# A change to a kernel

A Trainium2 kernel in raw Bass for eight cores. Each change is traced through the code before it is run; then its result is given, and at the end why.

## The inputs

From the reference program:

~~~python
kernel_name = 'mk_adj_preln_d1_adj_r2_b5b278'
_drawn_inputs = setup_inputs
def setup_inputs(seed: int=0):
    np.random.seed(seed)
    _w = jnp.asarray
    def _rec_inputs():
        import jax
        import jax.numpy as jnp
        _gk = jax.random.key(seed)
        x = -0.0001538 + 1 * jax.random.normal(jax.random.fold_in(_gk, 1), (8, 1024, 384), jnp.float32)
        _a = jax.random.bernoulli(jax.random.fold_in(_gk, 2), 0.00195312, (8, 1024, 1024))
        _af = _a.astype(jnp.float32)
        _af = _af * jax.random.uniform(jax.random.fold_in(_gk, 3), (8, 1024, 1024), jnp.float32, 0.05, 0.999992)
        adj = _af
        return (x, adj)
    x, adj = _rec_inputs()
    def _L0_gnn_setup():
        import jax, jax.numpy as jnp
        import numpy as np
        B, N, D, H = (8, 512, 384, 12)
        HD = D // H
        def _split_heads(x):
            b, n, _ = x.shape
            return x.reshape(b, n, H, HD).transpose(0, 2, 1, 3)
        key = jax.random.key(seed)
        ks = jax.random.split(key, 10)
        input_graph = jax.random.normal(ks[0], (B, N, D), dtype=jnp.float32)
        u = jax.random.uniform(ks[1], (B, N, N), dtype=jnp.float32)
        keep = jax.random.uniform(ks[2], (B, N, N)) < 0.15
        adj = jnp.where(keep, u, 0.0)
        s = 1.0 / np.sqrt(D)
        Wq = jax.random.normal(ks[3], (D, D), dtype=jnp.float32) * s
        bq = jnp.zeros((D,), dtype=jnp.float32)
        Wk = jax.random.normal(ks[4], (D, D), dtype=jnp.float32) * s
        bk = jnp.zeros((D,), dtype=jnp.float32)
        Wv = jax.random.normal(ks[5], (D, D), dtype=jnp.float32) * s
        bv = jnp.zeros((D,), dtype=jnp.float32)
        beta = jnp.asarray(0.1, dtype=jnp.float32)
        return {'input_graph': input_graph, 'adj': adj, 'Wq': Wq, 'bq': bq, 'Wk': Wk, 'bk': bk, 'Wv': Wv, 'bv': bv, 'beta': beta}
    _L0_gnn_all = _L0_gnn_setup()
    _L0_gnn_in = {k: v for k, v in _L0_gnn_all.items() if k in ('Wq', 'bq', 'Wk', 'bk', 'Wv', 'bv', 'beta')}
    del _L0_gnn_all
    return {'x': x, 'adj': adj, 'L0_gnn_Wq': _L0_gnn_in['Wq'], 'L0_gnn_bq': _L0_gnn_in['bq'], 'L0_gnn_Wk': _L0_gnn_in['Wk'], 'L0_gnn_bk': _L0_gnn_in['bk'], 'L0_gnn_Wv': _L0_gnn_in['Wv'], 'L0_gnn_bv': _L0_gnn_in['bv'], 'L0_gnn_beta': _L0_gnn_in['beta']}
def setup_inputs(seed=0):
    import zlib
    import numpy as np
    out = dict(_drawn_inputs(seed))
    spreads = {'L0_gnn_bq': (0.0, 0.776), 'L0_gnn_bk': (0.0, 0.8), 'L0_gnn_bv': (0.0, 0.1)}
    factors = {}
    for name, (base, spread) in spreads.items():
        noise = np.random.default_rng([zlib.crc32(name.encode()), seed]).standard_normal(out[name].shape)
        drawn = base * np.exp(spread * noise) if base else spread * noise
        out[name] = jnp.asarray(drawn.astype(out[name].dtype))
    for name, factor in factors.items():
        out[name] = (out[name] * factor).astype(out[name].dtype)
    return out
~~~

## The kernel

This version passes the check below.

~~~python
import math
from contextlib import ExitStack
import concourse.bass as bass
from concourse import mybir
B, N, D, H = 8, 1024, 384, 12
HD = D // H
P = 128
NT = N // P
KC = D // P
GH = P // HD
NG = H // GH
CW = 512
NHALF = N // CW
TPH = CW // P
EPS = 1e-5
SCALE = 1.0 / math.sqrt(HD)
MASKED = 9.0e15
BIG = 3.0e38
TERMS = ((0, 0), (1, 0), (0, 1))
SK = len(TERMS) * HD
PAIR = 2
PAIRS = NT // PAIR
S_SLOTS = 2
P_SLOTS = 4
T_SLOTS = 2 * GH
UNITS = H * NT
PAIR_UNITS = PAIR * H
GROUP_UNITS = PAIR * GH
GROUPS = UNITS // GROUP_UNITS
BLOCKS = 2 * KC * NHALF
K_BLOCKS = KC * NHALF
INVERT_AT, WEIGH_AT, MOVE_AT, TURN_AT, DIVIDE_AT = 3, 2, 10, 11, 13
STEPS = UNITS + DIVIDE_AT
K0, K1, Q0, Q1 = range(4)
BLOCK_ORDER = ((K0, 0), (Q0, 0), (K0, 1), (K1, 0), (Q0, 1), (K1, 1), (K0, 2), (K1, 2), (Q0, 2),
               (Q1, 0), (Q1, 1), (Q1, 2))
FIRST_OF_HALF1 = BLOCK_ORDER.index((K1, 0))
TURN_DURING = BLOCK_ORDER.index((K0, 1))
W_PIECES = ((0, 1), (1, KC))
ADD_FROM = (0, 1, 2, 4, 5, GROUPS - 1)
WEIGH_TOGETHER = 2
LATE_V = 2
EARLY_BLOCKS = BLOCKS - KC
LATE_BLOCKS_FROM = 1
STD_TILES = ((0, 2), (2, TPH), (TPH, NT))
WARM_UP = 12
WARM_AFTER = (0, 4, 0, 1)
X_TILES = ((0, 1), (1, 2), (2, 3), (3, TPH), (TPH, 6), (6, NT))
DMA = 16
STACKED = DMA * len(TERMS)
DVE_HALVES = 3
DVE_MASKS = 2
def piece(c):
    return 0 if c == 0 else 1
def unit(u):
    pair, r = divmod(u, PAIR_UNITS)
    return PAIR * pair + r % PAIR, r // PAIR, r % PAIR
def gnn_layer_kernel(nc, x, adj, Wq, bq, Wk, bk, Wv, bv, beta, out):
    fp32, f32r = mybir.dt.float32, mybir.dt.float32r
    ALU, ACT = mybir.AluOpType, mybir.ActivationFunctionType
    x_t = x.rearrange("(t p) d -> p t d", p=P)
    ctx = ExitStack()
    with ctx:
        def sb(name, shape, where=ctx):
            return where.enter_context(nc.sbuf_tensor(name, shape, fp32))
        def bank(name, banks=1):
            return ctx.enter_context(nc.psum_tensor(name, [P, banks, CW], fp32))
        def sem(name):
            return ctx.enter_context(nc.semaphore(name))
        ident = sb("ident", [P, P])
        b_k, nbq = (sb(n, [P, KC]) for n in ("b_k", "nbq"))
        b_rows = sb("b_rows", [2 * KC, P])
        b_v = sb("b_v", [P, D])
        nbeta = sb("nbeta", [P, 1])
        stats = sb("stats", [P, NT, 6])
        mv = sb("mv", [P, NT, 2])
        veps, rstd, expo = (sb(n, [P, NT]) for n in ("veps", "rstd", "expo"))
        v = sb("v", [P, NT, D])
        adj_t = sb("adj_t", [P, N])
        mask = [sb(f"mask{i}", [P, N]) for i in range(2 * PAIR)]
        adj_early = mask[DVE_MASKS:2 * DVE_MASKS]
        nmax = [sb(f"nmax{i}", [P, PAIR, H]) for i in range(2)]
        rsum = [sb(f"rsum{i}", [P, PAIR, H]) for i in range(2)]
        rinv = [sb(f"rinv{i}", [P, PAIR, GH]) for i in range(2)]
        oT = [sb(f"oT{i}", [P, PAIR, P]) for i in range(2)]
        o_sb = [sb(f"o_sb{i}", [P, PAIR, P]) for i in range(2)]
        x_res = sb("x_res", [P, PAIR, D])
        xb = sb("xb", [P, NT, D])
        ks = sb("ks", [SK, H, N])
        with ExitStack() as early:
            w_raw = [sb(f"w_raw{i}", [P, KC, D], early) for i in range(3)]
        qs = sb("qs", [SK, H, CW])
        with ExitStack() as early:
            wk = sb("wk", [P, 2, KC, D], early)
            k_stage = [sb("k_stage0", [P, 2, N], early)]
            hT0 = sb("hT0", [P, 2, KC, TPH, P], early)
            wv = sb("wv", [P, 2, KC, D], early)
            k_stage += [sb("k_stage1", [P, 2, N], early)]
            sb("unused", [P, CW], early)
            hT1 = sb("hT1", [P, 2, KC, TPH, P], early)
            wq = sb("wq", [P, 2, KC, D], early)
            k_stage += [sb("k_stage2", [P, 2, N], early)]
        q_stage = xb[:].rearrange("p t d -> p (t d)").rearrange("p (c s n) -> p c s n", s=2, c=KC)
        with ExitStack() as units:
            prob = [sb(f"prob{i}", [P, N], units) for i in range(P_SLOTS)]
            pT = [sb(f"pT{i}", [P, NT, PAIR, P], units) for i in range(T_SLOTS)]
        pT = pT[:4] + pT[-1:] + pT[4:-1]
        def stage(s, c, part):
            return k_stage[c][:, part, CW * s:CW * (s + 1)] if s < Q0 else q_stage[:, c, part]
        def h_half(part, i, half):
            return (hT0, hT1)[half][:, part, i]
        def h_tile(part, t):
            return (hT0, hT1)[t // TPH][:, part, :, t % TPH]
        ps_s = bank("ps_s", 2 * S_SLOTS)
        ps_t = [bank(f"ps_t{i}") for i in range(2)]
        ps_o = [bank(f"ps_o{i}") for i in range(2)]
        ps_h = (*ps_t, *ps_o)
        ps_v = ps_o
        def kq_bank(m):
            return ps_s[:, m % 4] if m < EARLY_BLOCKS else ps_o[m % 2][:, 0]
        x_ld = [sem(f"x_ld{i}") for i in range(len(X_TILES))]
        wk_ld, wq_ld = ([sem(f"{n}_ld{i}") for i in range(len(W_PIECES))] for n in ("wk", "wq"))
        wv_ld = sem("wv_ld")
        b_ld, bv_ld, beta_ld = sem("b_ld"), sem("bv_ld"), sem("beta_ld")
        b_mm, b_moved = sem("b_mm"), sem("b_moved")
        c_set = sem("c_set")
        c_neg = sem("c_neg")
        bn_done = sem("bn_done")
        mv_done = sem("mv_done")
        ve_done = sem("ve_done")
        rstd_done = sem("rstd_done")
        xn_done = sem("xn_done")
        ht_mm = sem("ht_mm")
        h_hi, h_lo = sem("h_hi"), sem("h_lo")
        wk_hi, wk_lo = sem("wk_hi"), sem("wk_lo")
        wq_hi, wq_lo = sem("wq_hi"), sem("wq_lo")
        wv_hi, wv_lo = sem("wv_hi"), sem("wv_lo")
        kq_mm = sem("kq_mm")
        kq_hi, kq_lo = sem("kq_hi"), sem("kq_lo")
        st_k = [[sem(f"st_k{c}{j}") for j in range(GH)] for c in range(KC)]
        st_q0 = [[sem(f"st_q0{c}{j}") for j in range(GH)] for c in range(KC)]
        st_q1 = [sem(f"st_q1{j}") for j in range(GH)]
        v_mm, v_ev = sem("v_mm"), sem("v_ev")
        v_copied, v_biased = sem("v_copied"), sem("v_biased")
        kq_full, late_lo = sem("kq_full"), sem("late_lo")
        adj_early_ld, adj_ld = sem("adj_early_ld"), sem("adj_ld")
        m_set = sem("m_set")
        m_part = sem("m_part")
        m_done = sem("m_done")
        qk_done = sem("qk_done")
        max_done = sem("max_done")
        exp_done = sem("exp_done")
        t_done = [sem(f"t_done{i}") for i in range(2)]
        pt_moved = [sem(f"pt_moved{i}") for i in range(2)]
        pv_done = sem("pv_done")
        o_moved = sem("o_moved")
        ot_done = sem("ot_done")
        ri_done = sem("ri_done")
        o_done = sem("o_done")
        res_done = sem("res_done")
        last_res_done = sem("last_res_done")
        xr_ld = sem("xr_ld")
        out_st = sem("out_st")
        def due(step, after):
            n, r = divmod(step - after + 1, GROUP_UNITS)
            return n - 1 if r == 0 and 1 <= n <= GROUPS else None
        def late_term(step):
            i, n = divmod(step - LATE_BLOCKS_FROM, len(TERMS))
            return (EARLY_BLOCKS + i, n) if 0 <= i < BLOCKS - EARLY_BLOCKS else None
        def late_block(step):
            term = late_term(step - 1)
            return term[0] if term is not None and term[1] == len(TERMS) - 1 else None
        def moves_half0(u):
            return "act" if u == UNITS - 1 else "dve"
        def moves_half1(u):
            return "act" if u < UNITS - DVE_HALVES else "dve"
        block = ctx.enter_context(nc.Block())
        def stack_q0(queue, c, j):
            for g, (_, b) in enumerate(TERMS):
                queue.dma_start(qs[HD * g:HD * (g + 1), GH * c + j, :],
                                stage(Q0, c, b)[HD * j:HD * (j + 1)]).then_inc(st_q0[c][j], DMA)
        @block.sync
        def _(sp):
            def load_x(i):
                tiles = slice(*X_TILES[i])
                sp.dma_start(xb[:, tiles, :], x_t[:, tiles, :]).then_inc(x_ld[i], DMA)
            def load_w(i, src, ld, n):
                cols = slice(P * W_PIECES[n][0], P * W_PIECES[n][1])
                sp.dma_start(w_raw[i][:, :, cols], src.rearrange("(c p) n -> p c n", p=P)[:, :, cols]).then_inc(ld, DMA)
            for i in range(4):
                load_x(i)
            load_w(0, Wk, wk_ld[0], 0)
            load_w(1, Wq, wq_ld[0], 0)
            for i, src in enumerate((bk, bq)):
                sp.dma_start(b_rows[KC * i:KC * (i + 1), :], src.rearrange("(c p) -> c p", p=P)).then_inc(b_ld, DMA)
            load_x(4)
            load_x(5)
            load_w(0, Wk, wk_ld[1], 1)
            load_w(1, Wq, wq_ld[1], 1)
            sp.dma_start(w_raw[2][:], Wv.rearrange("(c p) n -> p c n", p=P)).then_inc(wv_ld, DMA)
            sp.dma_start(nbeta[:], beta.rearrange("(o n) -> o n", o=1).to_broadcast([P, 1])).then_inc(beta_ld, DMA)
            for t in range(DVE_MASKS):
                sp.dma_start(adj_early[t][:], adj[P * t:P * (t + 1), :]).then_inc(adj_early_ld, DMA)
            sp.dma_start(b_v[:], bv.rearrange("(o n) -> o n", o=1).to_broadcast([P, D])).then_inc(bv_ld, DMA)
            def stack_k(c, j):
                for g, (a, _) in enumerate(TERMS):
                    sp.dma_start(ks[HD * g:HD * (g + 1), GH * c + j, :],
                                 k_stage[c][HD * j:HD * (j + 1), a]).then_inc(st_k[c][j], DMA)
            for c in range(KC):
                sp.wait_ge(kq_lo, BLOCK_ORDER.index((K1, c)) + 1)
                for j in range(GH):
                    stack_k(c, j)
            sp.wait_ge(kq_lo, BLOCK_ORDER.index((Q0, KC - 1)) + 1)
            for j in range(GH):
                stack_q0(sp, KC - 1, j)
            def stack_q1(j):
                for g, (_, b) in enumerate(TERMS):
                    sp.dma_start(qs[HD * g:HD * (g + 1), j::GH, :],
                                 q_stage[HD * j:HD * (j + 1), :, b]).then_inc(st_q1[j], DMA)
            def rows(a, pair):
                return a[PAIR * P * pair:PAIR * P * (pair + 1), :].rearrange("(s p) d -> p s d", p=P)
            for pair in range(PAIRS):
                if pair >= 1:
                    sp.wait_ge(out_st, DMA * pair)
                sp.dma_start(x_res[:], rows(x, pair)).then_inc(xr_ld, DMA)
                if pair == 1:
                    for j in range(GH):
                        sp.wait_ge(qk_done, PAIR_UNITS * pair + PAIR * (H - GH + j + 1))
                        if j == 0:
                            sp.wait_ge(late_lo, KC)
                        stack_q1(j)
                if pair == PAIRS - 1:
                    sp.wait_ge(res_done, GROUPS - 1)
                    sp.dma_start(rows(out, pair)[:, :, 0:D - P], x_res[:, :, 0:D - P]).then_inc(out_st, DMA)
                    sp.wait_ge(last_res_done, 1)
                    sp.dma_start(rows(out, pair)[:, :, D - P:D], x_res[:, :, D - P:D]).then_inc(out_st, DMA)
                else:
                    sp.wait_ge(res_done, NG * (pair + 1))
                    sp.dma_start(rows(out, pair), x_res[:]).then_inc(out_st, DMA)
            sp.wait_ge(out_st, DMA * (PAIRS + 1))
        @block.gpsimd
        def _(pool):
            nc.gpsimd.memset(ident[:], 0.0).then_inc(c_set, 1)
            nc.gpsimd.memset(expo[:], -0.5).then_inc(c_set, 1)
            pool.wait_ge(c_set, 2)
            nc.gpsimd.affine_select(out=ident[:], in_=ident[:], compare_op=ALU.not_equal, fill=1.0, base=0,
                                    pattern=[[-1, P]], channel_multiplier=1).then_inc(c_set, 1)
            def load_adj(t):
                pool.dma_start(adj_t[:], adj[P * t:P * (t + 1), :]).then_inc(adj_ld, DMA)
            def invert_std(i):
                part = slice(*STD_TILES[i])
                pool.wait_ge(ve_done, i + 1)
                nc.gpsimd.tensor_tensor(rstd[:, part], veps[:, part], expo[:, part], ALU.pow).then_inc(rstd_done, 1)
            invert_std(0)
            invert_std(1)
            for c in range(KC):
                if c == 1:
                    invert_std(2)
                pool.wait_ge(wk_hi, piece(c) + 1)
                cols = slice(P * c, P * (c + 1))
                nc.gpsimd.tensor_tensor(wk[:, 1, :, cols].bitcast(f32r), w_raw[0][:, :, cols], wk[:, 0, :, cols],
                                        ALU.subtract).then_inc(wk_lo, 1)
            load_adj(DVE_MASKS)
            for c in range(KC - 1):
                pool.wait_ge(kq_lo, BLOCK_ORDER.index((Q0, c)) + 1)
                if c == 0:
                    pool.wait_ge(wk_lo, KC)
                    pool.wait_ge(wq_lo, len(W_PIECES))
                else:
                    pool.wait_ge(wv_lo, 1)
                for j in range(GH):
                    stack_q0(pool, c, j)
            def add_x(n):
                pair, g = divmod(n, NG)
                pool.wait_ge(o_done, n + 1)
                pool.wait_ge(xr_ld, DMA * (pair + 1))
                cols = x_res[:, :, P * g:P * (g + 1)]
                nc.gpsimd.tensor_tensor(cols, o_sb[n % 2][:], cols, ALU.add).then_inc(res_done, 1)
            def finish_late():
                pool.wait_ge(bv_ld, DMA)
                for t in range(NT - LATE_V, NT):
                    pool.wait_ge(v_copied, t - (NT - LATE_V) + 1)
                    nc.gpsimd.tensor_tensor(v[:, t, :], v[:, t, :], b_v[:], ALU.add).then_inc(v_biased, 1)
                for m in range(EARLY_BLOCKS, BLOCKS):
                    s, c = BLOCK_ORDER[m]
                    pool.wait_ge(kq_full, m - EARLY_BLOCKS + 1)
                    low = stage(s, c, 1)
                    nc.gpsimd.tensor_tensor(low.bitcast(f32r), low, stage(s, c, 0), ALU.subtract).then_inc(late_lo, 1)
            pool.wait_ge(m_done, DVE_MASKS)
            for t in range(DVE_MASKS, NT):
                m = mask[t % (2 * PAIR)]
                pool.wait_ge(adj_ld, DMA * (t - DVE_MASKS + 1))
                if t >= 2 * PAIR:
                    pool.wait_ge(max_done, PAIR_UNITS * (t // PAIR - 1))
                nc.gpsimd.tensor_scalar(m[:], adj_t[:], 0.0, MASKED, ALU.is_le, ALU.mult).then_inc(m_part, 1)
                nc.gpsimd.tensor_scalar(adj_t[:], adj_t[:], nbeta[:, 0:1], None, ALU.mult).then_inc(m_part, 1)
                pool.wait_ge(m_part, 2 * (t - DVE_MASKS) + 2)
                nc.gpsimd.tensor_tensor(m[:], m[:], adj_t[:], ALU.add).then_inc(m_done, 1)
                if t + 1 < NT:
                    pool.wait_ge(m_done, t + 1)
                    load_adj(t + 1)
                if t == DVE_MASKS:
                    finish_late()
                if t + 1 >= 2 * PAIR:
                    for n in range(ADD_FROM[t + 1 - 2 * PAIR], ADD_FROM[t + 2 - 2 * PAIR]):
                        add_x(n)
        @block.scalar
        def _(act):
            def split_wk(n):
                cols = slice(P * W_PIECES[n][0], P * W_PIECES[n][1])
                act.wait_ge(wk_ld[n], DMA)
                nc.scalar.copy(wk[:, 0, :, cols].bitcast(f32r), w_raw[0][:, :, cols]).then_inc(wk_hi, 1)
            def split_wq(n):
                cols = slice(P * W_PIECES[n][0], P * W_PIECES[n][1])
                act.wait_ge(wq_ld[n], DMA)
                nc.scalar.activation(wq[:, 0, :, cols].bitcast(f32r), w_raw[1][:, :, cols], ACT.Copy,
                                     scale=-SCALE).then_inc(wq_hi, 1)
            def split_h(t):
                act.wait_ge(ht_mm, t + 1)
                nc.scalar.activation(h_tile(0, t).bitcast(f32r),
                                     ps_h[t % 4][:, 0, 0:D].rearrange("p (c n) -> p c n", c=KC),
                                     ACT.Relu).then_inc(h_hi, 1)
            def stage_high(m):
                s, c = BLOCK_ORDER[m]
                act.wait_ge(kq_mm, m + 1)
                if m == 0:
                    act.wait_ge(b_moved, 2)
                if s == Q1:
                    for j in range(GH):
                        act.wait_ge(st_q0[c][j], STACKED)
                nc.scalar.activation(stage(s, c, 0).bitcast(f32r), kq_bank(m), ACT.Identity,
                                     bias=(b_k if s < Q0 else nbq)[:, c:c + 1]).then_inc(kq_hi, 1)
            split_h(0)
            split_h(1)
            split_wk(0)
            split_h(2)
            split_h(3)
            split_wq(0)
            split_wk(1)
            stage_high(0)
            split_wq(1)
            stage_high(1)
            for t in range(TPH, NT):
                split_h(t)
            stage_high(2)
            act.wait_ge(wv_ld, DMA)
            nc.scalar.copy(wv[:, 0].bitcast(f32r), w_raw[2][:]).then_inc(wv_hi, 1)
            for m in range(3, EARLY_BLOCKS):
                stage_high(m)
            def stage_full(m):
                s, c = BLOCK_ORDER[m]
                nc.scalar.activation(stage(s, c, 1), kq_bank(m), ACT.Identity,
                                     bias=nbq[:, c:c + 1]).then_inc(kq_full, 1)
            def copy_v(t):
                act.wait_ge(v_mm, t + 1)
                nc.scalar.copy(v[:, t, :], ps_v[t % 2][:, 0, 0:D]).then_inc(v_copied, 1)
            def exponentials(u):
                t, h, s = unit(u)
                pair = t // PAIR
                act.wait_ge(max_done, u + 1)
                if u % PAIR_UNITS == 0 and pair >= 2:
                    act.wait_ge(ri_done, NG * (pair - 1))
                p = prob[u % P_SLOTS]
                nc.scalar.activation(p[:], p[:], ACT.Exp, bias=nmax[pair % 2][:, s, h:h + 1], scale=-1.0,
                                     accum_out=rsum[pair % 2][:, s, h:h + 1]).then_inc(exp_done, 1)
            def move_pt(u, half):
                act.wait_ge(t_done[half], u + 1)
                if u >= 2 * GROUP_UNITS:
                    act.wait_ge(pv_done, u // GROUP_UNITS - 1)
                if u in (4, 8):
                    for j in range(GH):
                        act.wait_ge(st_k[u // 4][j], STACKED)
                nc.scalar.copy(pT[u // PAIR % T_SLOTS][:, TPH * half:TPH * (half + 1), u % PAIR],
                               ps_t[half][:, 0].rearrange("p (k n) -> p k n", k=TPH)).then_inc(pt_moved[half], 1)
            def move_o(n):
                act.wait_ge(pv_done, n + 1)
                if n >= 2:
                    act.wait_ge(ot_done, n - 1)
                nc.scalar.copy(oT[n % 2][:], ps_o[n % 2][:, 0, 0:PAIR * P].rearrange("p (s n) -> p s n", s=PAIR)).then_inc(o_moved, 1)
            for step in range(STEPS):
                if step < UNITS:
                    exponentials(step)
                n = due(step, MOVE_AT)
                if n is not None:
                    move_o(n)
                if 0 <= step - 2 < UNITS and moves_half1(step - 2) == "act":
                    move_pt(step - 2, 1)
                if 0 <= step - 1 < UNITS and moves_half0(step - 1) == "act":
                    move_pt(step - 1, 0)
                if step < LATE_V:
                    copy_v(NT - LATE_V + step)
                m = late_block(step)
                if m is not None:
                    stage_high(m)
                    stage_full(m)
        @block.vector
        def _(dve):
            def statistics(t):
                for i, (first, _) in enumerate(X_TILES):
                    if t == first:
                        dve.wait_ge(x_ld[i], DMA)
                nc.vector.bn_stats(stats[:, t, :], xb[:, t, :]).then_inc(bn_done, 1)
            def moments(i):
                tiles, part = range(*STD_TILES[i]), slice(*STD_TILES[i])
                for t in tiles:
                    dve.wait_ge(bn_done, t + 1)
                    nc.vector.bn_aggr(mv[:, t, :], stats[:, t, :]).then_inc(mv_done, 1)
                dve.wait_ge(mv_done, part.stop)
                nc.vector.tensor_scalar(veps[:, part], mv[:, part, 1], EPS, None, ALU.add).then_inc(ve_done, 1)
            def normalise(t):
                for i, (first, _) in enumerate(STD_TILES):
                    if t == first:
                        dve.wait_ge(rstd_done, i + 1)
                nc.vector.tensor_scalar(xb[:, t, :], xb[:, t, :], mv[:, t, 0:1], rstd[:, t:t + 1],
                                        ALU.subtract, ALU.mult).then_inc(xn_done, 1)
            def split_h(t):
                dve.wait_ge(h_hi, t + 1)
                nc.vector.scalar_tensor_tensor(h_tile(1, t).bitcast(f32r),
                                               ps_h[t % 4][:, 0, 0:D].rearrange("p (c n) -> p c n", c=KC), 0.0,
                                               h_tile(0, t), ALU.max, ALU.subtract).then_inc(h_lo, 1)
            def stage_low(m):
                s, c = BLOCK_ORDER[m]
                dve.wait_ge(kq_hi, m + 1)
                nc.vector.scalar_tensor_tensor(stage(s, c, 1).bitcast(f32r), kq_bank(m),
                                               (b_k if s < Q0 else nbq)[:, c:c + 1], stage(s, c, 0),
                                               ALU.add, ALU.subtract).then_inc(kq_lo, 1)
            def split_wq(n):
                cols = slice(P * W_PIECES[n][0], P * W_PIECES[n][1])
                dve.wait_ge(wq_hi, n + 1)
                nc.vector.scalar_tensor_tensor(wq[:, 1, :, cols].bitcast(f32r), w_raw[1][:, :, cols], -SCALE,
                                               wq[:, 0, :, cols], ALU.mult, ALU.subtract).then_inc(wq_lo, 1)
            def move_v(t):
                dve.wait_ge(v_mm, t + 1)
                nc.vector.tensor_tensor(v[:, t, :], ps_v[t % 2][:, 0, 0:D], b_v[:], ALU.add).then_inc(v_ev, 1)
            def make_mask(t):
                if t == 0:
                    dve.wait_ge(adj_early_ld, DMA * DVE_MASKS)
                nc.vector.tensor_scalar(mask[t][:], adj_early[t][:], 0.0, MASKED, ALU.is_le, ALU.mult).then_inc(m_set, 1)
                dve.wait_ge(m_set, t + 1)
                nc.vector.scalar_tensor_tensor(mask[t][:], adj_early[t][:], nbeta[:, 0:1], mask[t][:],
                                               ALU.mult, ALU.add).then_inc(m_done, 1)
            for i in range(2):
                for t in range(*STD_TILES[i]):
                    statistics(t)
                moments(i)
                if i == 0:
                    normalise(0)
                    normalise(1)
            split_h(0)
            split_h(1)
            normalise(2)
            normalise(3)
            statistics(4)
            statistics(5)
            split_h(2)
            split_h(3)
            statistics(6)
            statistics(7)
            moments(2)
            split_wq(0)
            dve.wait_ge(b_mm, 1)
            nc.vector.tensor_copy(b_k[:], ps_s[:, 3, 0:KC]).then_inc(b_moved, 1)
            nc.vector.tensor_scalar(nbq[:], ps_s[:, 3, KC:2 * KC], -SCALE, None, ALU.mult).then_inc(b_moved, 1)
            for t in range(TPH, NT):
                normalise(t)
            stage_low(0)
            split_wq(1)
            stage_low(1)
            for t in range(TPH, NT):
                split_h(t)
            stage_low(2)
            dve.wait_ge(wv_hi, 1)
            nc.vector.tensor_tensor(wv[:, 1].bitcast(f32r), w_raw[2][:], wv[:, 0], ALU.subtract).then_inc(wv_lo, 1)
            stage_low(3)
            dve.wait_ge(beta_ld, DMA)
            nc.vector.tensor_scalar(nbeta[:], nbeta[:], -1.0, None, ALU.mult).then_inc(c_neg, 1)
            dve.wait_ge(c_neg, 1)
            for m in range(4, EARLY_BLOCKS):
                stage_low(m)
                if m - 4 < DVE_MASKS:
                    make_mask(m - 4)
            dve.wait_ge(bv_ld, DMA)
            for t in range(NT - LATE_V):
                move_v(t)
            def masked_max(u):
                t, h, s = unit(u)
                dve.wait_ge(qk_done, u + 1)
                if u >= P_SLOTS:
                    dve.wait_ge(t_done[1], u - P_SLOTS + 1)
                if h == 0:
                    dve.wait_ge(m_done, t + 1)
                b = 2 * (u % S_SLOTS)
                nc.vector.tensor_tensor_reduce(
                    out=prob[u % P_SLOTS][:], in0=ps_s[:, b:b + 2, :],
                    in1=mask[t % (2 * PAIR)][:].rearrange("p (a n) -> p a n", a=2), scale=1.0, scalar=BIG,
                    op0=ALU.add, op1=ALU.min, accum_out=nmax[t // PAIR % 2][:, s, h:h + 1]).then_inc(max_done, 1)
            def move_pt(u, half):
                dve.wait_ge(t_done[half], u + 1)
                if u >= 2 * GROUP_UNITS:
                    dve.wait_ge(pv_done, u // GROUP_UNITS - 1)
                if u in (4, 8):
                    for j in range(GH):
                        dve.wait_ge(st_k[u // 4][j], STACKED)
                nc.vector.tensor_copy(pT[u // PAIR % T_SLOTS][:, TPH * half:TPH * (half + 1), u % PAIR],
                                      ps_t[half][:, 0].rearrange("p (k n) -> p k n", k=TPH)).then_inc(pt_moved[half], 1)
            def invert_sums(n):
                pair, g = divmod(n, NG)
                dve.wait_ge(exp_done, GROUP_UNITS * (n + 1))
                if n >= 2:
                    dve.wait_ge(o_done, n - 1)
                nc.vector.reciprocal(rinv[n % 2][:], rsum[pair % 2][:, :, GH * g:GH * (g + 1)]).then_inc(ri_done, 1)
            def divide(n):
                dve.wait_ge(ri_done, n + 1)
                dve.wait_ge(ot_done, n + 1)
                if n >= 2:
                    dve.wait_ge(res_done, n - 1)
                nc.vector.tensor_tensor(o_sb[n % 2][:].rearrange("p s (h d) -> p (s h) d", h=GH),
                                        ps_o[n % 2][:, 0, 0:PAIR * P].rearrange("p (h d) -> p h d", d=HD),
                                        rinv[n % 2][:].rearrange("p s h -> p (s h)").unsqueeze(2).to_broadcast([P, PAIR * GH, HD]),
                                        ALU.mult).then_inc(o_done, 1)
            def add_x(n):
                pair, g = divmod(n, NG)
                dve.wait_ge(o_done, n + 1)
                dve.wait_ge(xr_ld, DMA * (pair + 1))
                cols = x_res[:, :, P * g:P * (g + 1)]
                nc.vector.tensor_tensor(cols, o_sb[n % 2][:], cols, ALU.add).then_inc(last_res_done, 1)
            for step in range(STEPS):
                if step < UNITS:
                    masked_max(step)
                u = step - 2
                if 0 <= u < UNITS and moves_half0(u) == "dve":
                    move_pt(u, 0)
                if 0 <= u < UNITS and moves_half1(u) == "dve":
                    move_pt(u, 1)
                n = due(step, INVERT_AT)
                if n is not None:
                    invert_sums(n)
                n = due(step, DIVIDE_AT)
                if n is not None:
                    divide(n)
                    if n == GROUPS - 1:
                        add_x(n)
        @block.tensor
        def _(pe):
            pe.wait_ge(c_set, 3)
            def warm(times):
                for _ in range(times):
                    nc.tensor.matmul(ps_s[:, 0, 0:P], ident[:], ident[:], start=True, stop=True)
            def turn_h(t):
                pe.wait_ge(xn_done, t + 1)
                if t >= 4:
                    pe.wait_ge(h_lo, t - 3)
                for c in range(KC):
                    last = nc.tensor.transpose(ps_h[t % 4][:, 0, P * c:P * (c + 1)],
                                               xb[:, t, P * c:P * (c + 1)], ident[:])
                last.then_inc(ht_mm, 1)
            def project_kq(m, n):
                s, c = BLOCK_ORDER[m]
                half, w = s % 2, (wk if s < Q0 else wq)
                a, b = TERMS[n]
                if n == 0:
                    if m == EARLY_BLOCKS:
                        pe.wait_ge(v_copied, LATE_V)
                    elif m == BLOCKS - 1:
                        pe.wait_ge(kq_full, 1)
                    elif 4 <= m < EARLY_BLOCKS:
                        pe.wait_ge(kq_lo, m - 3)
                    if m == 3:
                        pe.wait_ge(b_moved, 2)
                if m in (0, FIRST_OF_HALF1):
                    pe.wait_ge(h_lo if b else h_hi, TPH * (half + 1))
                if s == K0:
                    pe.wait_ge(wk_lo if a else wk_hi, c + 1 if a else piece(c) + 1)
                if s == Q0:
                    pe.wait_ge(wq_lo if a else wq_hi, piece(c) + 1)
                for i in range(KC):
                    last = nc.tensor.matmul(kq_bank(m), w[:, a, i, P * c:P * (c + 1)].bitcast(f32r),
                                            h_half(b, i, half).bitcast(f32r),
                                            start=(n == i == 0), stop=(n == len(TERMS) - 1 and i == KC - 1))
                if n == len(TERMS) - 1:
                    last.then_inc(kq_mm, 1)
            def turn_biases():
                pe.wait_ge(b_ld, 2 * DMA)
                nc.tensor.transpose(ps_s[:, 3, 0:2 * KC], b_rows[:], ident[0:2 * KC, 0:2 * KC]).then_inc(b_mm, 1)
            def project_v(t):
                if t == 0:
                    pe.wait_ge(wv_lo, 1)
                if t >= 2:
                    pe.wait_ge(v_ev, t - 1)
                for n, (a, b) in enumerate(TERMS):
                    for i in range(KC):
                        last = nc.tensor.matmul(ps_v[t % 2][:, 0, 0:D], h_tile(a, t)[:, i].bitcast(f32r),
                                                wv[:, b, i].bitcast(f32r),
                                                start=(n == i == 0), stop=(n == len(TERMS) - 1 and i == KC - 1))
                last.then_inc(v_mm, 1)
            def scores(u):
                t, h, s = unit(u)
                if u == 0:
                    for j in range(GH):
                        pe.wait_ge(st_k[0][j], STACKED)
                if t == 0:
                    pe.wait_ge(st_k[h // GH][h % GH], STACKED)
                    pe.wait_ge(st_q0[h // GH][h % GH], STACKED)
                if t == TPH and h < GH:
                    pe.wait_ge(st_q1[h], STACKED)
                if u == 0:
                    pe.wait_ge(kq_lo, EARLY_BLOCKS)
                if u >= S_SLOTS:
                    pe.wait_ge(max_done, u - S_SLOTS + 1)
                for k in range(NHALF):
                    last = nc.tensor.matmul(ps_s[:, 2 * (u % S_SLOTS) + k],
                                            qs[:, h, P * (t % TPH):P * (t % TPH + 1)].bitcast(f32r),
                                            ks[:, h, CW * k:CW * (k + 1)].bitcast(f32r), start=True, stop=True)
                last.then_inc(qk_done, 1)
            def turn_probs(u, half):
                if half == 0:
                    pe.wait_ge(exp_done, u + 1)
                if u >= 1:
                    pe.wait_ge(pt_moved[half], u)
                for k in range(TPH):
                    cols = slice(CW * half + P * k, CW * half + P * (k + 1))
                    last = nc.tensor.transpose(ps_t[half][:, 0, P * k:P * (k + 1)], prob[u % P_SLOTS][:, cols], ident[:])
                last.then_inc(t_done[half], 1)
            def weigh_values(n, k):
                g = n % NG
                if k == 0:
                    pe.wait_ge(pt_moved[0], GROUP_UNITS * (n + 1))
                    if n >= 2:
                        pe.wait_ge(o_done, n - 1)
                    else:
                        pe.wait_ge(kq_full, 2 + n)
                    if n == 0:
                        pe.wait_ge(v_ev, NT - LATE_V)
                        pe.wait_ge(v_biased, LATE_V)
                if k == TPH:
                    pe.wait_ge(pt_moved[1], GROUP_UNITS * (n + 1))
                for j in range(GH):
                    h = GH * g + j
                    last = nc.tensor.matmul(ps_o[n % 2][HD * j:HD * (j + 1), 0, 0:PAIR * P], v[:, k, HD * h:HD * (h + 1)],
                                            pT[(GH * n + j) % T_SLOTS][:, k], start=(k == 0), stop=(k == NT - 1))
                if k == NT - 1:
                    last.then_inc(pv_done, 1)
            def turn_output(n):
                pe.wait_ge(o_moved, n + 1)
                for s in range(PAIR):
                    last = nc.tensor.transpose(ps_o[n % 2][:, 0, P * s:P * (s + 1)], oT[n % 2][:, s], ident[:])
                last.then_inc(ot_done, 1)
            warm(WARM_UP)
            for t in range(TPH):
                turn_h(t)
                warm(WARM_AFTER[t])
            for m in range(EARLY_BLOCKS):
                for n in range(len(TERMS)):
                    project_kq(m, n)
                    if m == 0 and n == len(TERMS) - 1:
                        turn_biases()
                    if m == TURN_DURING and n < 2:
                        for t in (TPH + 2 * n, TPH + 2 * n + 1):
                            turn_h(t)
            for t in range(NT - LATE_V - 1):
                project_v(t)
            scores(0)
            project_v(NT - LATE_V - 1)
            scores(1)
            project_v(NT - LATE_V)
            for step in range(STEPS):
                if step + S_SLOTS < UNITS:
                    scores(step + S_SLOTS)
                if step == 0:
                    project_v(NT - 1)
                u = step - 1
                if 0 <= u < UNITS:
                    turn_probs(u, 0)
                n, k = divmod(step - WEIGH_AT - GROUP_UNITS + 1, NT)
                if 0 <= n < GROUPS and (k + 1) % WEIGH_TOGETHER == 0:
                    for together in range(k + 1 - WEIGH_TOGETHER, k + 1):
                        weigh_values(n, together)
                if 0 <= u < UNITS:
                    turn_probs(u, 1)
                term = late_term(step)
                if term is not None:
                    project_kq(*term)
                n = due(step, TURN_AT)
                if n is not None:
                    turn_output(n)
BATCHED = ("x", "adj")
SHARED = ("L0_gnn_Wq", "L0_gnn_bq", "L0_gnn_Wk", "L0_gnn_bk", "L0_gnn_Wv", "L0_gnn_bv", "L0_gnn_beta")
def kernel(**inputs):
    import numpy as np
    import concourse.bacc as bacc
    from concourse.bass_utils import run_bass_kernel_spmd
    nc = bacc.Bacc("TRN2", target_bir_lowering=False, num_devices=1)
    maps, args = [{} for _ in range(B)], []
    for name in BATCHED + SHARED:
        a = np.ascontiguousarray(inputs[name]).reshape(np.shape(inputs[name]) or (1,))
        for core in range(B):
            maps[core][f"in_{name}"] = a[core] if name in BATCHED else a
        one = maps[0][f"in_{name}"]
        args.append(nc.dram_tensor(f"in_{name}", one.shape, mybir.dt.from_np(one.dtype), kind="ExternalInput").ap())
    args.append(nc.dram_tensor("out", (N, D), mybir.dt.float32, kind="ExternalOutput").ap())
    gnn_layer_kernel(nc, *args)
    r = run_bass_kernel_spmd(nc, maps, core_ids=list(range(B)))
    return np.stack([r.results[core]["out"] for core in range(B)])
~~~

## The check

Each version is built for the chip and then run in the instruction-level simulator with its race detector on. The run must end, and the outputs must be finite and agree with the reference within bounds. A version can fail by a data race, a semaphore race, a deadlock, NaN or inf, wrong values, a read of memory that it has not written, or a refusal by the build. The simulator fills memory that was never written with NaN and refuses most reads of bytes that still belong to an earlier tile.

## Change 1, to the kernel above

~~~diff
--- before.py
+++ after.py
@@ -29,8 +29,10 @@
 GROUPS = UNITS // GROUP_UNITS
 BLOCKS = 2 * KC * NHALF
 K_BLOCKS = KC * NHALF
-INVERT_AT, WEIGH_AT, MOVE_AT, TURN_AT, DIVIDE_AT = 3, 2, 10, 11, 13
+INVERT_AT, WEIGH_AT, MOVE_AT, TURN_AT, DIVIDE_AT = 3, 2, 10, 12, 13
 STEPS = UNITS + DIVIDE_AT
+T_BANKS = 3
+RING_FROM = 10
 K0, K1, Q0, Q1 = range(4)
 BLOCK_ORDER = ((K0, 0), (Q0, 0), (K0, 1), (K1, 0), (Q0, 1), (K1, 1), (K0, 2), (K1, 2), (Q0, 2),
                (Q1, 0), (Q1, 1), (Q1, 2))
@@ -48,13 +50,34 @@
 X_TILES = ((0, 1), (1, 2), (2, 3), (3, TPH), (TPH, 6), (6, NT))
 DMA = 16
 STACKED = DMA * len(TERMS)
-DVE_HALVES = 3
+DVE_HALVES = 0
 DVE_MASKS = 2
 def piece(c):
     return 0 if c == 0 else 1
 def unit(u):
     pair, r = divmod(u, PAIR_UNITS)
     return PAIR * pair + r % PAIR, r // PAIR, r % PAIR
+def due(step, after):
+    n, r = divmod(step - after + 1, GROUP_UNITS)
+    return n - 1 if r == 0 and 1 <= n <= GROUPS else None
+def turned_order():
+    order = []
+    for step in range(STEPS):
+        u, n = step - 1, due(step, TURN_AT)
+        if 0 <= u < UNITS:
+            order.append((u, 0))
+        if n is not None:
+            order.append((n, "o"))
+        if 0 <= u < UNITS:
+            order.append((u, 1))
+    first = 2 * RING_FROM
+    banks, last, here = {}, {}, {}
+    for i, turned in enumerate(order):
+        b = i % 2 if i < first else (i - first) % T_BANKS
+        banks[turned], last[turned] = b, here.get(b)
+        here[b] = turned
+    return banks, last
+T_BANK, T_BEFORE = turned_order()
 def gnn_layer_kernel(nc, x, adj, Wq, bq, Wk, bk, Wv, bv, beta, out):
     fp32, f32r = mybir.dt.float32, mybir.dt.float32r
     ALU, ACT = mybir.AluOpType, mybir.ActivationFunctionType
@@ -112,12 +135,12 @@
         def h_tile(part, t):
             return (hT0, hT1)[t // TPH][:, part, :, t % TPH]
         ps_s = bank("ps_s", 2 * S_SLOTS)
-        ps_t = [bank(f"ps_t{i}") for i in range(2)]
-        ps_o = [bank(f"ps_o{i}") for i in range(2)]
-        ps_h = (*ps_t, *ps_o)
-        ps_v = ps_o
+        ps_t = [bank(f"ps_t{i}") for i in range(T_BANKS)]
+        ps_o = bank("ps_o")
+        ps_h = (*ps_t, ps_o)
+        ps_v = (ps_t[2], ps_o)
         def kq_bank(m):
-            return ps_s[:, m % 4] if m < EARLY_BLOCKS else ps_o[m % 2][:, 0]
+            return ps_s[:, m % 4] if m < EARLY_BLOCKS else ps_v[m % 2][:, 0]
         x_ld = [sem(f"x_ld{i}") for i in range(len(X_TILES))]
         wk_ld, wq_ld = ([sem(f"{n}_ld{i}") for i in range(len(W_PIECES))] for n in ("wk", "wq"))
         wv_ld = sem("wv_ld")
@@ -161,9 +184,6 @@
         last_res_done = sem("last_res_done")
         xr_ld = sem("xr_ld")
         out_st = sem("out_st")
-        def due(step, after):
-            n, r = divmod(step - after + 1, GROUP_UNITS)
-            return n - 1 if r == 0 and 1 <= n <= GROUPS else None
         def late_term(step):
             i, n = divmod(step - LATE_BLOCKS_FROM, len(TERMS))
             return (EARLY_BLOCKS + i, n) if 0 <= i < BLOCKS - EARLY_BLOCKS else None
@@ -171,7 +191,7 @@
             term = late_term(step - 1)
             return term[0] if term is not None and term[1] == len(TERMS) - 1 else None
         def moves_half0(u):
-            return "act" if u == UNITS - 1 else "dve"
+            return "dve"
         def moves_half1(u):
             return "act" if u < UNITS - DVE_HALVES else "dve"
         block = ctx.enter_context(nc.Block())
@@ -371,12 +391,12 @@
                     for j in range(GH):
                         act.wait_ge(st_k[u // 4][j], STACKED)
                 nc.scalar.copy(pT[u // PAIR % T_SLOTS][:, TPH * half:TPH * (half + 1), u % PAIR],
-                               ps_t[half][:, 0].rearrange("p (k n) -> p k n", k=TPH)).then_inc(pt_moved[half], 1)
+                               ps_t[T_BANK[u, half]][:, 0].rearrange("p (k n) -> p k n", k=TPH)).then_inc(pt_moved[half], 1)
             def move_o(n):
                 act.wait_ge(pv_done, n + 1)
                 if n >= 2:
                     act.wait_ge(ot_done, n - 1)
-                nc.scalar.copy(oT[n % 2][:], ps_o[n % 2][:, 0, 0:PAIR * P].rearrange("p (s n) -> p s n", s=PAIR)).then_inc(o_moved, 1)
+                nc.scalar.copy(oT[n % 2][:], ps_o[:, 0, 0:PAIR * P].rearrange("p (s n) -> p s n", s=PAIR)).then_inc(o_moved, 1)
             for step in range(STEPS):
                 if step < UNITS:
                     exponentials(step)
@@ -502,7 +522,7 @@
                     for j in range(GH):
                         dve.wait_ge(st_k[u // 4][j], STACKED)
                 nc.vector.tensor_copy(pT[u // PAIR % T_SLOTS][:, TPH * half:TPH * (half + 1), u % PAIR],
-                                      ps_t[half][:, 0].rearrange("p (k n) -> p k n", k=TPH)).then_inc(pt_moved[half], 1)
+                                      ps_t[T_BANK[u, half]][:, 0].rearrange("p (k n) -> p k n", k=TPH)).then_inc(pt_moved[half], 1)
             def invert_sums(n):
                 pair, g = divmod(n, NG)
                 dve.wait_ge(exp_done, GROUP_UNITS * (n + 1))
@@ -515,7 +535,7 @@
                 if n >= 2:
                     dve.wait_ge(res_done, n - 1)
                 nc.vector.tensor_tensor(o_sb[n % 2][:].rearrange("p s (h d) -> p (s h) d", h=GH),
-                                        ps_o[n % 2][:, 0, 0:PAIR * P].rearrange("p (h d) -> p h d", d=HD),
+                                        ps_t[T_BANK[n, "o"]][:, 0, 0:PAIR * P].rearrange("p (h d) -> p h d", d=HD),
                                         rinv[n % 2][:].rearrange("p s h -> p (s h)").unsqueeze(2).to_broadcast([P, PAIR * GH, HD]),
                                         ALU.mult).then_inc(o_done, 1)
             def add_x(n):
@@ -612,23 +632,31 @@
                                             qs[:, h, P * (t % TPH):P * (t % TPH + 1)].bitcast(f32r),
                                             ks[:, h, CW * k:CW * (k + 1)].bitcast(f32r), start=True, stop=True)
                 last.then_inc(qk_done, 1)
+            def wait_bank(turned):
+                last = T_BEFORE[turned]
+                if last is None:
+                    if T_BANK[turned] == 2:
+                        pe.wait_ge(kq_full, 2)
+                elif last[1] == "o":
+                    pe.wait_ge(o_done, last[0] + 1)
+                else:
+                    pe.wait_ge(pt_moved[last[1]], last[0] + 1)
             def turn_probs(u, half):
                 if half == 0:
                     pe.wait_ge(exp_done, u + 1)
-                if u >= 1:
-                    pe.wait_ge(pt_moved[half], u)
+                wait_bank((u, half))
                 for k in range(TPH):
                     cols = slice(CW * half + P * k, CW * half + P * (k + 1))
-                    last = nc.tensor.transpose(ps_t[half][:, 0, P * k:P * (k + 1)], prob[u % P_SLOTS][:, cols], ident[:])
+                    last = nc.tensor.transpose(ps_t[T_BANK[u, half]][:, 0, P * k:P * (k + 1)], prob[u % P_SLOTS][:, cols], ident[:])
                 last.then_inc(t_done[half], 1)
             def weigh_values(n, k):
                 g = n % NG
                 if k == 0:
                     pe.wait_ge(pt_moved[0], GROUP_UNITS * (n + 1))
-                    if n >= 2:
-                        pe.wait_ge(o_done, n - 1)
+                    if n >= 1:
+                        pe.wait_ge(o_moved, n)
                     else:
-                        pe.wait_ge(kq_full, 2 + n)
+                        pe.wait_ge(kq_full, 3)
                     if n == 0:
                         pe.wait_ge(v_ev, NT - LATE_V)
                         pe.wait_ge(v_biased, LATE_V)
@@ -636,14 +664,15 @@
                     pe.wait_ge(pt_moved[1], GROUP_UNITS * (n + 1))
                 for j in range(GH):
                     h = GH * g + j
-                    last = nc.tensor.matmul(ps_o[n % 2][HD * j:HD * (j + 1), 0, 0:PAIR * P], v[:, k, HD * h:HD * (h + 1)],
+                    last = nc.tensor.matmul(ps_o[HD * j:HD * (j + 1), 0, 0:PAIR * P], v[:, k, HD * h:HD * (h + 1)],
                                             pT[(GH * n + j) % T_SLOTS][:, k], start=(k == 0), stop=(k == NT - 1))
                 if k == NT - 1:
                     last.then_inc(pv_done, 1)
             def turn_output(n):
                 pe.wait_ge(o_moved, n + 1)
+                wait_bank((n, "o"))
                 for s in range(PAIR):
-                    last = nc.tensor.transpose(ps_o[n % 2][:, 0, P * s:P * (s + 1)], oT[n % 2][:, s], ident[:])
+                    last = nc.tensor.transpose(ps_t[T_BANK[n, "o"]][:, 0, P * s:P * (s + 1)], oT[n % 2][:, s], ident[:])
                 last.then_inc(ot_done, 1)
             warm(WARM_UP)
             for t in range(TPH):
@@ -675,14 +704,14 @@
                 if 0 <= n < GROUPS and (k + 1) % WEIGH_TOGETHER == 0:
                     for together in range(k + 1 - WEIGH_TOGETHER, k + 1):
                         weigh_values(n, together)
+                n = due(step, TURN_AT)
+                if n is not None:
+                    turn_output(n)
                 if 0 <= u < UNITS:
                     turn_probs(u, 1)
                 term = late_term(step)
                 if term is not None:
                     project_kq(*term)
-                n = due(step, TURN_AT)
-                if n is not None:
-                    turn_output(n)
 BATCHED = ("x", "adj")
 SHARED = ("L0_gnn_Wq", "L0_gnn_bq", "L0_gnn_Wk", "L0_gnn_bk", "L0_gnn_Wv", "L0_gnn_bv", "L0_gnn_beta")
 def kernel(**inputs):
~~~

### Trace

1. The diff, hunk by hunk.
- Constants: `TURN_AT` goes from 11 to 12; `T_BANKS = 3` and `RING_FROM = 10` are new.
- `DVE_HALVES = 0`; `due` moves to module level; `turned_order` computes `T_BANK` and `T_BEFORE`.
- PSUM: `ps_t` has three banks, `ps_o` one; `ps_h`, `ps_v` and `kq_bank` are renamed onto them.
- `moves_half0` always returns "dve".
- Both `move_pt`, `move_o` and `divide` read new banks; the turned output goes into the `ps_t` ring.
- `wait_bank` replaces the `pt_moved[half] >= u` wait; `weigh_values` waits on `o_moved` or `kq_full >= 3`.
- `turn_output` moves between `turn_probs(u, 0)` and `turn_probs(u, 1)`.

2. Space and names. `ps_s` takes 4 banks, `ps_t` 3, `ps_o` 1: 8 in all, the count the Trainium skill gives on its PSUM page. No SBUF changes. `due` at module level uses `GROUP_UNITS`, `GROUPS`, `STEPS` and `UNITS`, all defined above it. Values: GH = 4, NG = 3, GROUP_UNITS = 8, GROUPS = 12, UNITS = 96, STEPS = 109. Keys `(n, "o")` cannot collide with `(u, 0)` or `(u, 1)`.

3. Early phase. `ps_h` was (t0, t1, o0, o1) and is now (t0, t1, t2, o), with `ps_v` the last two. This renames o0 to `ps_t[2]` and o1 to `ps_o`. Does `project_v(0)` in `ps_t[2]` overwrite h tile 6 too early? It waits `wv_lo >= 1`, which DVE raises after `split_h(7)`. Later tiles wait `v_ev >= t - 1`, the reader of the same bank two tiles back. Closed.

4. Late blocks. Blocks 9, 10, 11 go to `ps_o`, `ps_t[2]`, `ps_o`. Block 9 waits `v_copied >= 2`, so tiles 6 and 7 have left both banks. Block 11 waits `kq_full >= 1`: block 9's `stage_full` follows its `stage_high` on ACT, a strict FIFO queue by the skill's PSUM page. Block 10 issues behind block 9's wait. Closed.

5. Turn order against PE program order. `turned_order` appends (u,0), then (n,"o"), then (u,1); PE issues `turn_probs(u, 0)`, weigh, `turn_output`, `turn_probs(u, 1)`. `due(step, 12)` gives n = 0 at step 19, n = 9 at 91, n = 10 at 99, n = 11 at 107. All lie below STEPS = 109, so all twelve outputs have keys.

6. Ring by hand. Indices 0..19 are units 0..9 on banks 0 and 1. Index 20 (10,0) is bank 0, after (9,0); 21 (10,1) is bank 1, after (9,1); 22 (11,0) is bank 2 with no predecessor; 23 (11,1) is bank 0, after (10,0). Can (11,0) overwrite block 10? `T_BANK == 2` makes it wait `kq_full >= 2`, which follows both reads of block 10. PE reaches it at step 12; block 10's products end at PE step 6 and ACT evacuates them at step 7. Neither a race nor a cycle.

7. Counts in `wait_bank`. A (u, half) predecessor waits `pt_moved[half] >= u + 1`. Half 0 is raised only by DVE, in unit order; half 1 only by ACT, since `u < UNITS - 0` always holds. Each value therefore means exactly that unit was moved. An "o" predecessor waits `o_done >= n + 1`, raised by `divide(n)`, the bank's only reader. No increment can stand in for another.

8. First output. Index 36 (18,0) is bank 1, 37 (0,o) bank 2, 38 (18,1) bank 0, 39 (19,0) bank 1, 40 (19,1) bank 2. (0,o) waits on index 34, (17,0): `pt_moved[0] >= 18`, from DVE step 19. That step needs `scores(19)` (PE step 17) and `t_done[0] >= 18` (PE step 18). Index 38 waits on (17,1), moved in ACT step 19, whose `max_done` also comes from DVE step 19.

9. Does (19,1) at PE step 20 deadlock on `o_done >= 1`? `divide(0)` runs in DVE step 20. Ahead of it are `masked_max(20)`, needing `qk_done >= 21` from PE step 18 and `t_done[1] >= 17` from PE step 17, and `move_pt(18, 0)`, needing PE step 19. The divide itself needs `ot_done >= 1` from PE step 19. All precede. Then (20,0) at index 41 waits on (18,1), moved at ACT step 20. Closed.

10. From n = 2 on, `divide(n)` also waits `res_done >= n - 1`, so PE now leans on Pool sooner. `divide(4)` at DVE step 52 needs adds 0..2; Pool performs 2 and 3 after mask 5, which needs `max_done >= 24`. `divide(6)` at step 68 needs add 4, after mask 6 and `max_done >= 48`. Add 6 needs the third `x_res` load, behind `qk_done >= 48` (scores 47, PE step 45) and `res_done >= 6`; it is required at step 84. No dependency points forward.

11. One output bank. `weigh_values(0, 0)` issues at PE step 10 and waits `kq_full >= 3`. ACT evacuates block 11 in its step 10. Before that ACT needs `max_done >= 11` (scores 10 at PE step 8), `t_done[1] >= 9` (PE step 9) and `kq_mm >= 12` (PE step 9). PE is not waiting on itself. For n = 1 at step 18 the wait is `o_moved >= 1`: `move_o(0)` in ACT step 17, after `pv_done >= 1` from PE step 16. `ps_o`'s sole reader is then `move_o`, so dropping the `o_done` wait there loses nothing.

12. `oT` reuse: `move_o(n)` waits `ot_done >= n - 1`, meaning `turn_output(n - 2)` at PE step 8n + 3, while `move_o(n)` is at ACT step 8n + 17. Moving the turn one step later keeps it ahead of the divide at step 8n + 20.

13. Tail. The order ends (94,1), (95,0), (95,1), (10,o), (11,o). (10,o) waits on (94,1), ACT step 96. (11,o) waits on (95,0), DVE step 97; it issues at 107 and `divide(11)` is at 108. `move_o(10)` at ACT step 97 precedes `move_pt(95, 1)`, and needs `pv_done >= 11` from PE step 96, which needs `pt_moved[1] >= 88`. `weigh_values(11, 0)` at step 98 waits `o_moved >= 11`; k = 4 at step 102 waits `pt_moved[1] >= 96`. ACT loops to step 108, so every half is moved.

14. Legality and accumulation. `divide` still has one PSUM tensor input. Each turn fits in one bank; a group accumulates alone in `ps_o`, each head in its own quadrant as before. Other turns write other banks, so no `first_mm` clears a partial sum. `prob` reuse still hangs on `t_done[1]`, raised after half 0 in PE order.

15. No fault was found. The riskiest access is the turned output sharing the ring with the probability halves; `pe.wait_ge(o_done, last[0] + 1)` and `pt_moved[last[1]] >= last[0] + 1`, with the order matched in step 5, close it. The forecast is a pass; the residue of doubt lies in a cycle among Pool, SP and PE.

Verdict before the run: it passes the check (chance of passing: 91 in 100).

### Result

The version passed the check. It also gave the right result on a Trainium2 chip.

## Why change 1 passed

A near version failed with a semaphore race:

~~~text
SemaphoreRace: DVE (I-1621) increments semaphore 180:pt_moved1 from 93 to 94 and is not ordered after PE (I-3694)'s wait for it >= 93, which can be met by Activation (I-857) (incremented it to 93) and also by this update: on hardware the wait may pass after either.
~~~

From that version to this one:

~~~diff
--- before.py
+++ after.py
@@ -30,5 +30,5 @@
 BLOCKS = 2 * KC * NHALF
 K_BLOCKS = KC * NHALF
-INVERT_AT, WEIGH_AT, MOVE_AT, TURN_AT, DIVIDE_AT = 3, 2, 10, 11, 12
+INVERT_AT, WEIGH_AT, MOVE_AT, TURN_AT, DIVIDE_AT = 3, 2, 10, 12, 13
 STEPS = UNITS + DIVIDE_AT
 T_BANKS = 3
@@ -51,5 +51,5 @@
 DMA = 16
 STACKED = DMA * len(TERMS)
-DVE_HALVES = 3
+DVE_HALVES = 0
 DVE_MASKS = 2
 def piece(c):
@@ -192,5 +192,5 @@
             return term[0] if term is not None and term[1] == len(TERMS) - 1 else None
         def moves_half0(u):
-            return "act" if u == UNITS - 1 else "dve"
+            return "dve"
         def moves_half1(u):
             return "act" if u < UNITS - DVE_HALVES else "dve"
@@ -548,9 +548,4 @@
                 if step < UNITS:
                     masked_max(step)
-                n = due(step, DIVIDE_AT)
-                if n is not None:
-                    divide(n)
-                    if n == GROUPS - 1:
-                        add_x(n)
                 u = step - 2
                 if 0 <= u < UNITS and moves_half0(u) == "dve":
@@ -561,4 +556,9 @@
                 if n is not None:
                     invert_sums(n)
+                n = due(step, DIVIDE_AT)
+                if n is not None:
+                    divide(n)
+                    if n == GROUPS - 1:
+                        add_x(n)
         @block.tensor
         def _(pe):
~~~

The place most likely to break is `wait_bank`'s `pe.wait_ge(pt_moved[last[1]], last[0] + 1)`, which takes a count as proof that one particular unit has left its bank. That holds only if every increment that the wait does not count is ordered after the wait or after the increments that it counts, as is the case when one in-order engine raises them all. `DVE_HALVES = 0` makes ACT raise all 96 counts of `pt_moved[1]`, and `return "dve"` makes DVE raise all of `pt_moved[0]`.

In the near version `DVE_HALVES = 3` gave units 93 to 95 to DVE. With three banks, (92,1) is followed in its bank by (94,0), so the wait for 93 stands after `turn_probs(93, 1)`. By then `t_done[1]` can already let DVE move unit 93 while ACT still owes unit 92, so either increment can bring the count to 93. That is the message's pair: DVE from 93 to 94 against ACT to 93.

The original kernel had the same mixed ownership. Its `pe.wait_ge(pt_moved[half], u)` stood before unit u's own transposes, so DVE could not move unit 93 until the wait for 93 had passed.

By the code, the old `"act" if u == UNITS - 1` had the same shape on `pt_moved[0]`; the message does not name it. The deciding rule, that a wait must not be met by different unordered increments, is in the message.

The trace in hindsight. The forecast was right. Step 7 decided it: "Half 0 is raised only by DVE, in unit order; half 1 only by ACT". Recounting `u < UNITS - 0` over units 0 to 95 confirms it.

Step 2 has one slip that changes nothing: `due` uses only `GROUP_UNITS` and `GROUPS`, while `STEPS` and `UNITS` are used by `turned_order`, which also stands below their definitions. The ring indices of steps 6, 8 and 13, the `o_done` chain of step 9 and the Pool chain of step 10 recount as written.

The doubt left open in step 15, "a cycle among Pool, SP and PE", is settled by the run that ended, and the chip gave the right result. Step 7 closed the near version's risk without working out why mixed owners had been safe under the old wait.

To carry over. When a shared ring of PSUM banks moves a wait on a move counter to after a later unit's transposes, check that every increment the wait does not count is ordered after the wait or after the increments it counts, the last few units included; one in-order engine making every increment of that counter is enough.
